# A change to a kernel

A Trainium2 kernel in Tile. Each change is traced through the code before it is run; then its result is given, and at the end why.

## The inputs

From the reference program:

~~~python
kernel_name = 'mk_sandwich_d1_jaxref_r8_e87f48'
~~~

The reference program's inputs, by name, type and shape:

~~~text
L0_attn_hidden_states: float32 [1, 2048, 256]
L0_attn_Wqkv_w: float32 [4096, 256]
L0_attn_Wqkv_b: float32 [4096]
L0_attn_lambda_q1: float32 [128]
L0_attn_lambda_k1: float32 [128]
L0_attn_lambda_q2: float32 [128]
L0_attn_lambda_k2: float32 [128]
L0_attn_subln_w: float32 [256]
L0_attn_out_w: float32 [256, 2048]
L0_attn_out_b: float32 [256]
L0_ffn_SU_ug: float32 [256]
L0_ffn_SU_dp: float32 [1024]
L0_ffn_Wscale_ug: float32 [2048]
L0_ffn_Wscale_dp: float32 [256]
L0_ffn_W_up: float32 [1024, 256]
L0_ffn_W_gate: float32 [1024, 256]
L0_ffn_W_down: float32 [256, 1024]
~~~

## The kernel

This version passes the check below.

~~~python
import math
from contextlib import ExitStack
import concourse.bass as bass
import concourse.tile as tile
from concourse import mybir
from concourse.bass import ts
from concourse.masks import make_causal_mask, make_identity
from concourse._compat import with_exitstack
F32 = mybir.dt.float32
AF = mybir.ActivationFunctionType
ALU = mybir.AluOpType
AX = mybir.AxisListType
PSUM = bass.MemoryType.PSUM
P = 128
S = 2048
HID = 256
H = 16
KV = 8
D = 128
NPAIR = H // 2
NG = KV // 2
INTER = 1024
NT = S // P
NB = S // 512
NFC = INTER // P
NS = S // 256
EPS = 1e-5
LAMBDA_INIT = 0.8 - 0.6 * math.exp(-0.3 * 1)
SCALE = D ** (-0.5)
LAG = 3
MASKED = -1e30
LOWEST = -3e38
C_QKB = 0
C_SUBLN = 24
C_SUUG = 26
C_SUDP = 28
C_WSUG = 36
NCOL = 52
@with_exitstack
def kernel_body(
    ctx: ExitStack,
    tc: tile.TileContext,
    x: bass.AP,
    wqkvT: bass.AP,
    vbias: bass.AP,
    lams: bass.AP,
    outwT: bass.AP,
    outb: bass.AP,
    cols: bass.AP,
    wscale_dp: bass.AP,
    wupT: bass.AP,
    wgateT: bass.AP,
    wdownT: bass.AP,
    had: bass.AP,
    out: bass.AP,
):
    nc = tc.nc
    const = ctx.enter_context(tc.tile_pool(name="const", bufs=1))
    ident = const.tile([P, P], F32, name="ident")
    make_identity(nc, ident)
    mask = const.tile([P, P], F32, name="mask")
    make_causal_mask(nc, mask, MASKED)
    mhalf = const.tile([P, 4], F32, name="mhalf")
    nc.gpsimd.memset(mhalf, -0.5)
    colv = const.tile([P, NCOL], F32, name="colv")
    hadm = const.tile([P, P], F32, name="hadm")
    outb_bc = const.tile([P, HID], F32, name="outb_bc")
    nlam = const.tile([P, 1], F32, name="nlam")
    acc = const.tile([P, NT, HID], F32, name="acc")
    def rstd_of(pool, src, n, tag):
        st = pool.tile([P, 4, 6], F32, tag="st" + tag, name="st" + tag)
        mv = pool.tile([P, 4, 2], F32, tag="mv" + tag, name="mv" + tag)
        for t in range(n):
            nc.vector.bn_stats(st[:, t, :], src[:, t, :])
            nc.vector.bn_aggr(mv[:, t, :], st[:, t, :])
        ve = pool.tile([P, 4], F32, tag="ve" + tag, name="ve" + tag)
        nc.vector.tensor_scalar(ve[:, :n], mv[:, :n, 1], EPS, None, ALU.add)
        rstd = pool.tile([P, 4], F32, tag="rs" + tag, name="rs" + tag)
        nc.gpsimd.tensor_tensor(rstd[:, :n], ve[:, :n], mhalf[:, :n], ALU.pow)
        return mv, rstd
    def normalise(dst, src, mv, rstd, t):
        nc.vector.tensor_scalar(
            dst, src, mv[:, t, 0:1], rstd[:, t : t + 1], ALU.subtract, ALU.mult
        )
    x4 = x.rearrange("(b t p) d -> b p t d", p=P, t=4)
    x2 = x.rearrange("(b t p) d -> b p t d", p=P, t=2)
    outv = out.rearrange("(b t p) d -> b p t d", p=P, t=2)
    with ExitStack() as actx:
        ep = actx.enter_context(tc.tile_pool(name="ep", bufs=3))
        op = actx.enter_context(tc.tile_pool(name="op", bufs=2))
        sm = actx.enter_context(tc.tile_pool(name="sm", bufs=4))
        wop = actx.enter_context(tc.tile_pool(name="wop", bufs=1))
        qkp = actx.enter_context(tc.tile_pool(name="qkp", bufs=1))
        dram = actx.enter_context(tc.tile_pool(name="dram", bufs=4, space=bass.MemoryType.DRAM))
        ps_s = actx.enter_context(tc.tile_pool(name="ps_s", bufs=3, space=PSUM))
        ps_o = actx.enter_context(tc.tile_pool(name="ps_o", bufs=2, space=PSUM))
        actx.enter_context(tc.manual_schedule())
        heads = [qkp.tile([P, S], F32, name=f"h{j}") for j in range(6)]
        qT, kT = heads[:4], heads[4:]
        vt = qkp.tile([P, NT, HID], F32, name="v")
        xstack = ExitStack()
        xtp = xstack.enter_context(tc.tile_pool(name="xtp", bufs=1, side="right"))
        xnT = xtp.tile([P, 2, S], F32, name="xnT")
        wsrc = wqkvT.rearrange("(c p) o -> p c o", p=P)
        loaded = {}
        def load_qkv(g, engine, pieces=1):
            wq = xtp.tile([P, 2, 1024], F32, tag="wq", name=f"wq_{g}")
            vb = xtp.tile([P, 256], F32, tag="vb", name=f"vb_{g}")
            step = 512 // pieces
            for lo in range(0, 512, step):
                engine.dma_start(
                    wq[:, :, lo : lo + step], wsrc[:, :, g * 512 + lo : g * 512 + lo + step]
                )
            for lo, at in ((512, 2048 + g * 256), (768, 3072 + g * 256)):
                engine.dma_start(wq[:, :, lo : lo + 256], wsrc[:, :, at : at + 256])
            nc.gpsimd.dma_start(vb, vbias[:, ts(g, 256)].to_broadcast([P, 256]))
            loaded[g] = wq, vb
        wos = {}
        def load_wo(g):
            wo = wop.tile([P, 2, 2, HID], F32, tag="wo", name=f"wo_{g}")
            nc.gpsimd.dma_start(
                wo.rearrange("p h c o -> p (h c) o"),
                outwT[ts(g, 512), :].rearrange("(k p) o -> p k o", p=P),
            )
            wos[g] = wo
        def scale_wo(g):
            for c in range(2):
                nc.vector.tensor_scalar(
                    wos[g][:, :, c, :],
                    wos[g][:, :, c, :],
                    colv[:, C_SUBLN + c : C_SUBLN + c + 1],
                    1.0 - LAMBDA_INIT,
                    ALU.mult,
                    ALU.mult,
                )
        def project_heads(g, nb, j2, both=True):
            wq, _ = loaded[g]
            cols4 = ts(nb, 512)
            pp = ps_s.tile([P, 1024], F32, tag="sc", name=f"pp_{g}_{nb}_{j2}")
            for h in range(2):
                j = 2 * j2 + h
                for c in range(2):
                    nc.tensor.matmul(
                        pp[:, ts(h, 512)],
                        lhsT=wq[:, c, ts(j, P)],
                        rhs=xnT[:, c, cols4],
                        start=(c == 0),
                        stop=(c == 1),
                    )
            for h in range(2):
                j = 2 * j2 + h
                col = g * 4 + j if j < 4 else H + g * 2 + j - 4
                bias = colv[:, C_QKB + col : C_QKB + col + 1]
                dst = heads[j][:, cols4]
                if h == 0 or not both:
                    nc.scalar.activation(dst, pp[:, ts(h, 512)], AF.Identity, bias=bias)
                else:
                    nc.vector.tensor_scalar(dst, pp[:, ts(h, 512)], bias, None, ALU.add)
        def project_values(g, nb):
            wq, vb = loaded[g]
            pp = ps_s.tile([P, 1024], F32, tag="sc", name=f"pv_{g}_{nb}")
            for t in range(4):
                for c in range(2):
                    nc.tensor.matmul(
                        pp[:, ts(t, 256)],
                        lhsT=xnT[:, c, ts(nb * 4 + t, P)],
                        rhs=wq[:, c, 768:1024],
                        start=(c == 0),
                        stop=(c == 1),
                    )
            nc.vector.tensor_tensor(
                vt[:, ts(nb, 4), :],
                pp.rearrange("p (t e) -> p t e", e=256),
                vb.unsqueeze(1).to_broadcast([P, 4, 256]),
                ALU.add,
            )
        class Unit:
            def __init__(self, g, i, ps):
                self.g, self.i, self.ps = g, i, ps
                self.np = len(ps)
                self.nk = i + 1
                self.L = self.nk * P
                self.ng = self.nk if self.np == 2 else (self.nk + 1) // 2
                self.n = f"{g}_{i}_{ps[0]}"
            def half(self, h):
                return [(h, 0), (h, 1)] if self.np == 2 else [(0, h)]
        def begin(u):
            u.es = [ep.tile([P, S], F32, tag=f"e{m}", name=f"e{m}_{u.n}", bufs=2 + m) for m in range(2)]
            u.mx = sm.tile([P, 4, 2], F32, tag="mx", name=f"mx_{u.n}")
            u.last = sm.tile([P, 4], F32, tag="last", name=f"last_{u.n}")
            u.nb = sm.tile([P, 4], F32, tag="nb", name=f"nb_{u.n}")
            u.d = sm.tile([P, 2, 2], F32, tag="d", name=f"d_{u.n}")
        def scores(u, half):
            for a, m in u.half(half):
                k0 = 2 * a + m
                p = u.ps[a]
                e = u.es[m][:, a * u.L : (a + 1) * u.L]
                nch = (u.L + 1023) // 1024
                best = LOWEST
                for c in range(nch):
                    w = min(1024, u.L - c * 1024)
                    sc = ps_s.tile([P, 1024], F32, tag="sc", name=f"sc_{u.n}_{k0}_{c}")
                    for lo in range(0, w, 512):
                        ww = min(512, w - lo)
                        nc.tensor.matmul(
                            sc[:, lo : lo + ww],
                            lhsT=qT[2 * p + m][:, ts(u.i, P)],
                            rhs=kT[m][:, c * 1024 + lo : c * 1024 + lo + ww],
                            start=True,
                            stop=True,
                        )
                    full = w if c < nch - 1 else w - P
                    if full:
                        nc.vector.tensor_scalar(
                            e[:, c * 1024 : c * 1024 + full],
                            sc[:, :full],
                            1.0,
                            best,
                            ALU.mult,
                            ALU.max,
                            accum_out=u.mx[:, k0, c : c + 1],
                        )
                        best = u.mx[:, k0, c : c + 1]
                    if c == nch - 1:
                        nc.vector.tensor_tensor_reduce(
                            e[:, u.L - P : u.L],
                            sc[:, full : full + P],
                            mask,
                            1.0,
                            best,
                            ALU.add,
                            ALU.max,
                            accum_out=u.last[:, k0 : k0 + 1],
                        )
            lo, hi = (2 * half, 2 * half + 2) if u.np == 2 else (half, half + 1)
            nc.vector.tensor_scalar(u.nb[:, lo:hi], u.last[:, lo:hi], -SCALE, None, ALU.mult)
        def exponentials(u, half):
            for a, m in u.half(half):
                e = u.es[m][:, a * u.L : (a + 1) * u.L]
                nc.scalar.activation(
                    e,
                    e,
                    AF.Exp,
                    bias=u.nb[:, 2 * a + m : 2 * a + m + 1],
                    scale=SCALE,
                    accum_out=u.d[:, a, m : m + 1],
                )
        def pad(u):
            if u.np == 1 and u.nk % 2:
                nc.gpsimd.memset(u.es[0][:, u.L : u.L + P], 0.0)
        def combine(u):
            d1, d2 = u.d[:, : u.np, 0], u.d[:, : u.np, 1]
            r2 = sm.tile([P, 2], F32, tag="r2", name=f"r2_{u.n}")
            nc.vector.reciprocal(r2[:, : u.np], d2)
            cf = sm.tile([P, 2], F32, tag="cf", name=f"cf_{u.n}")
            nc.vector.scalar_tensor_tensor(
                cf[:, : u.np], d1, nlam, r2[:, : u.np], ALU.mult, ALU.mult
            )
            u.ed = sm.tile([P, 2], F32, tag="ed", name=f"ed_{u.n}", bufs=8)
            for a in range(u.np):
                e0, e1 = (u.es[m][:, a * u.L : (a + 1) * u.L] for m in range(2))
                nc.vector.scalar_tensor_tensor(
                    e0, e1, cf[:, a : a + 1], e0, ALU.mult, ALU.add
                )
            turn(u)
            nc.vector.scalar_tensor_tensor(
                u.ed[:, : u.np], d1, EPS, d1, ALU.mult, ALU.mult
            )
        def turn(u):
            e, x = u.es
            ng = u.ng
            xv = x[:, : 256 * ng].rearrange("p (g a c r) -> p r g a c", a=4, g=ng, r=2)
            order = "p (r g a c) -> p r g a c" if u.np == 2 else "p (g r a c) -> p r g a c"
            ev = e[:, : 256 * ng].rearrange(order, g=ng, r=2, a=4)
            for r in range(2):
                nc.vector.transpose(xv[:, r], ev[:, r])
            dr = dram.tile([NT // 2, 4, 32, 4, 64], F32, tag="dr", name=f"dr_{u.n}")
            nc.sync.dma_start(
                dr[:ng].rearrange("g b q a w -> (b q) g (a w)"),
                x[:, : 256 * ng].rearrange("p (g w) -> p g w", g=ng),
            )
            u.pt = ep.tile([P, S], F32, tag="pt", name=f"pt_{u.n}")
            for a in range(4):
                nc.sync.dma_start(
                    u.pt[ts(a, 32), : 256 * ng].rearrange("p (k w) -> p k w", w=64),
                    dr[:ng, :, :, a, :].rearrange("g b q w -> q (g b) w"),
                )
        def values(u):
            po = ps_o.tile([P, 512], F32, tag="o", name=f"po_{u.n}")
            ptv = u.pt[:, : 256 * u.ng].rearrange("p (g q r) -> p g r q", q=P, r=2)
            for a in range(u.np):
                for kc in range(u.nk):
                    g, r = (kc, a) if u.np == 2 else (kc // 2, kc % 2)
                    nc.tensor.matmul(
                        po[:, ts(a, HID)],
                        lhsT=ptv[:, g, r, :],
                        rhs=vt[:, kc, :],
                        start=(kc == 0),
                        stop=(kc == u.i),
                    )
            u.osb = op.tile([P, 512], F32, tag="osb", name=f"osb_{u.n}")
            nc.scalar.copy(u.osb[:, : u.np * HID], po[:, : u.np * HID])
            junk = op.tile([P, HID], F32, tag="junk", name=f"junk_{u.n}", bufs=1)
            u.ss = sm.tile([P, 2], F32, tag="ss", name=f"ss_{u.n}")
            for a in range(u.np):
                nc.scalar.activation(
                    junk, u.osb[:, ts(a, HID)], AF.Square, accum_out=u.ss[:, a : a + 1]
                )
        def inverse(u):
            w = sm.tile([P, 2], F32, tag="u", name=f"u_{u.n}")
            nc.vector.scalar_tensor_tensor(
                w[:, : u.np], u.ss[:, : u.np], 1.0 / 256.0, u.ed[:, : u.np], ALU.mult, ALU.add
            )
            u.f = sm.tile([P, 2], F32, tag="f", name=f"f_{u.n}")
            nc.gpsimd.tensor_tensor(u.f[:, : u.np], w[:, : u.np], mhalf[:, : u.np], ALU.pow)
        def turn_out(u):
            pt = ps_o.tile([P, 512], F32, tag="o", name=f"pot_{u.n}")
            for c in range(2 * u.np):
                nc.tensor.transpose(pt[:, ts(c, P)], u.osb[:, ts(c, P)], ident)
            u.oT = op.tile([P, 512], F32, tag="oT", name=f"oT_{u.n}")
            nc.scalar.copy(u.oT[:, : u.np * HID], pt[:, : u.np * HID])
        def project_out(u):
            u.po = ps_o.tile([P, 512], F32, tag="o", name=f"pout_{u.n}")
            for a in range(u.np):
                for c in range(2):
                    nc.tensor.matmul(
                        u.po[:, ts(a, HID)],
                        lhsT=u.oT[:, ts(2 * a + c, P)],
                        rhs=wos[u.g][:, u.ps[a], c, :],
                        start=(c == 0),
                        stop=(c == 1),
                    )
        def accumulate(u):
            for a in range(u.np):
                before = outb_bc if u.g == 0 and u.ps[a] == 0 else acc[:, u.i, :]
                nc.vector.scalar_tensor_tensor(
                    acc[:, u.i, :], u.po[:, ts(a, HID)], u.f[:, a : a + 1], before, ALU.mult, ALU.add
                )
        pstack = ExitStack()
        xin = pstack.enter_context(tc.tile_pool(name="xin", bufs=3, side="right"))
        xsm = pstack.enter_context(tc.tile_pool(name="xsm", bufs=2, side="right"))
        xts = []
        for b in range(NB):
            xt = xin.tile([P, 4, HID], F32, tag="xt", name=f"xt_{b}")
            nc.sync.dma_start(xt, x4[b])
            xts.append(xt)
        nc.gpsimd.dma_start(colv, cols)
        load_qkv(0, nc.scalar, pieces=2)
        def norm_in(b):
            xt = xts[b]
            mv, rstd = rstd_of(xsm, xt, 4, "x")
            for t in range(4):
                normalise(xt[:, t, :], xt[:, t, :], mv, rstd, t)
        def turn_in(b):
            xt = xts[b]
            pst = ps_s.tile([P, 1024], F32, tag="sc", name=f"pst_{b}").rearrange(
                "p (c q) -> p c q", c=2
            )
            for t in range(4):
                for c in range(2):
                    nc.tensor.transpose(pst[:, c, ts(t, P)], xt[:, t, ts(c, P)], ident)
            nc.scalar.copy(xnT[:, 0, ts(b, 512)], pst[:, 0])
            nc.vector.tensor_copy(xnT[:, 1, ts(b, 512)], pst[:, 1])
        lt = xsm.tile([P, 4, D], F32, tag="lt", name="lt", bufs=1)
        def load_lambdas():
            nc.gpsimd.dma_start(
                lt.rearrange("p k d -> p (k d)"), lams.to_broadcast([P, 4 * D])
            )
            load_wo(0)
            nc.gpsimd.dma_start(outb_bc, outb.to_broadcast([P, HID]))
            nc.gpsimd.dma_start(hadm, had)
        def lambdas():
            ls = xsm.tile([P, 2], F32, tag="ls", name="ls", bufs=1)
            for k in range(2):
                nc.vector.tensor_mul(lt[:, 2 * k, :], lt[:, 2 * k, :], lt[:, 2 * k + 1, :])
            nc.vector.tensor_reduce(
                ls, lt.rearrange("p (k two) d -> p k two d", two=2)[:, :, 0, :], AX.X, ALU.add
            )
            le = xsm.tile([P, 2], F32, tag="le", name="le", bufs=1)
            nc.scalar.activation(le, ls, AF.Exp)
            nc.vector.scalar_tensor_tensor(
                nlam, le[:, 1:2], LAMBDA_INIT, le[:, 0:1], ALU.subtract, ALU.subtract
            )
            scale_wo(0)
        ffn = {}
        def load_ffn():
            xstack.close()
            ffw = actx.enter_context(tc.tile_pool(name="ffw", bufs=1, side="right"))
            ffn["up"] = ffw.tile([P, 2, INTER], F32, name="wup")
            ffn["gate"] = ffw.tile([P, 2, INTER], F32, name="wgate")
            ffn["down"] = ffw.tile([P, NFC, HID], F32, name="wdown")
            nc.gpsimd.dma_start(ffn["up"], wupT.rearrange("(c p) f -> p c f", p=P))
            nc.gpsimd.dma_start(ffn["gate"], wgateT.rearrange("(c p) f -> p c f", p=P))
            nc.gpsimd.dma_start(ffn["down"], wdownT.rearrange("(c p) o -> p c o", p=P))
            ffn["tmp_stack"] = ExitStack()
            ffn["tmp"] = ffn["tmp_stack"].enter_context(
                tc.tile_pool(name="fold", bufs=1, side="right")
            )
            ffn["wsd"] = ffn["tmp"].tile([P, HID], F32, name="wsd")
            nc.gpsimd.dma_start(ffn["wsd"], wscale_dp.to_broadcast([P, HID]))
        def mix_in(which):
            w = ffn[which]
            sd = ffn["tmp"].tile([P, 2, INTER], F32, tag="t0", name=f"sd_{which}")
            nc.vector.tensor_add(sd[:, 0, :], w[:, 0, :], w[:, 1, :])
            nc.vector.tensor_sub(sd[:, 1, :], w[:, 0, :], w[:, 1, :])
            ffn["mixed"] = sd
        def fold_in(which):
            w, sd = ffn[which], ffn["mixed"]
            for c in range(2):
                pf = ps_s.tile([P, 1024], F32, tag="sc", name=f"pf_{which}_{c}")
                for k in range(2):
                    nc.tensor.matmul(
                        pf[:, ts(k, 512)],
                        lhsT=hadm,
                        rhs=sd[:, c, ts(k, 512)],
                        start=True,
                        stop=True,
                    )
                nc.vector.tensor_scalar(
                    w[:, c, :],
                    pf,
                    colv[:, C_SUUG + c : C_SUUG + c + 1],
                    1.0 / 16.0,
                    ALU.mult,
                    ALU.mult,
                )
        def mix_down(n):
            h = 1 << n
            src = ffn["mixed"] if n else ffn["down"]
            bt = ffn["tmp"].tile([P, NFC, HID], F32, tag=f"t{n % 2}", name=f"bt{n}")
            sv = src.rearrange("p (g two h) o -> p g two (h o)", two=2, h=h)
            dv = bt.rearrange("p (g two h) o -> p g two (h o)", two=2, h=h)
            nc.vector.tensor_add(dv[:, :, 0, :], sv[:, :, 0, :], sv[:, :, 1, :])
            nc.vector.tensor_sub(dv[:, :, 1, :], sv[:, :, 0, :], sv[:, :, 1, :])
            ffn["mixed"] = bt
            if n == 2:
                nc.vector.tensor_scalar(ffn["wsd"], ffn["wsd"], 1.0 / 32.0, None, ALU.mult)
        def fold_down(q):
            src = ffn["mixed"]
            pf = ps_s.tile([P, 1024], F32, tag="sc", name=f"pfd_{q}")
            for k in range(2):
                nc.tensor.matmul(
                    pf[:, ts(k, 512)],
                    lhsT=hadm,
                    rhs=src[:, 4 * q + 2 * k : 4 * q + 2 * k + 2, :],
                    start=True,
                    stop=True,
                )
            for k in range(4):
                j = 4 * q + k
                nc.vector.scalar_tensor_tensor(
                    ffn["down"][:, j, :],
                    pf[:, ts(k, HID)],
                    colv[:, C_SUDP + j : C_SUDP + j + 1],
                    ffn["wsd"],
                    ALU.mult,
                    ALU.mult,
                )
        def open_ffn():
            ffn["tmp_stack"].close()
            ffn["p"] = actx.enter_context(tc.tile_pool(name="fp", bufs=3, side="right"))
        def load_x(b):
            ffn["xr", b] = ffn["p"].tile([P, 2, HID], F32, tag="xr", name=f"xr_{b}", bufs=2)
            nc.gpsimd.dma_start(ffn["xr", b], x2[b])
        def front1(b):
            ffn["ln", b] = rstd_of(ffn["p"], acc[:, ts(b, 2), :], 2, "a")
        def front2(b):
            y = acc[:, ts(b, 2), :]
            for t in range(2):
                normalise(y[:, t, :], y[:, t, :], *ffn["ln", b], t)
            nc.vector.tensor_add(y, ffn["xr", b], y)
            ffn["ln", b] = rstd_of(ffn["p"], y, 2, "b")
        def front3(b):
            for t in range(2):
                normalise(ffn["xr", b][:, t, :], acc[:, 2 * b + t, :], *ffn["ln", b], t)
        def turn_ffn(b):
            xr = ffn["xr", b]
            tx = ps_o.tile([P, 512], F32, tag="o", name=f"tx_{b}")
            for c in range(2):
                for t in range(2):
                    nc.tensor.transpose(tx[:, ts(2 * c + t, P)], xr[:, t, ts(c, P)], ident)
            xnT = ffn["p"].tile([P, 2, 256], F32, tag="fxnT", name=f"fxnT_{b}", bufs=2)
            nc.scalar.copy(xnT.rearrange("p c q -> p (c q)"), tx)
            ffn["xnT", b] = xnT
        def hidden(b, k):
            ps = ps_s.tile([P, 1024], F32, tag="sc", name=f"gu_{b}_{k}")
            xnT = ffn["xnT", b]
            for j in range(2):
                fc = 2 * k + j
                for n, which in enumerate(("gate", "up")):
                    for c in range(2):
                        nc.tensor.matmul(
                            ps[:, ts(2 * j + n, 256)],
                            lhsT=ffn[which][:, c, ts(fc, P)],
                            rhs=xnT[:, c, :],
                            start=(c == 0),
                            stop=(c == 1),
                        )
            for j in range(2):
                fc = 2 * k + j
                pg, pu = ps[:, ts(2 * j, 256)], ps[:, ts(2 * j + 1, 256)]
                wsu = colv[:, C_WSUG + fc : C_WSUG + fc + 1]
                wsg = colv[:, C_WSUG + NFC + fc : C_WSUG + NFC + fc + 1]
                hT = ffn["p"].tile([P, 256], F32, tag="hT", name=f"hT_{b}_{fc}", bufs=11)
                nc.scalar.activation(hT, pg, AF.Sigmoid, scale=wsg)
                nc.vector.scalar_tensor_tensor(hT, pg, wsg, hT, ALU.mult, ALU.mult)
                nc.vector.scalar_tensor_tensor(hT, pu, wsu, hT, ALU.mult, ALU.mult)
                ffn["hT", b, fc] = hT
        def back(b):
            pd = ps_o.tile([P, 2, HID], F32, tag="o", name=f"pd_{b}")
            for t in range(2):
                for fc in range(NFC):
                    nc.tensor.matmul(
                        pd[:, t, :],
                        lhsT=ffn["hT", b, fc][:, ts(t, P)],
                        rhs=ffn["down"][:, fc, :],
                        start=(fc == 0),
                        stop=(fc == NFC - 1),
                    )
            ffn["pd", b] = pd
        def finish1(b, lo=0, n=2):
            ffn["ln", b, lo] = rstd_of(ffn["p"], ffn["pd", b][:, lo : lo + n, :], n, "c")
        def finish2(b, lo=0, n=2):
            tag, bufs = ("xr", 2) if lo else ("y", 1)
            z = ffn["p"].tile([P, 2, HID], F32, tag=tag, name=f"y_{b}_{lo}", bufs=bufs)[:, :n, :]
            for t in range(n):
                normalise(z[:, t, :], ffn["pd", b][:, lo + t, :], *ffn["ln", b, lo], t)
            nc.vector.tensor_add(z, z, acc[:, 2 * b + lo : 2 * b + lo + n, :])
            nc.sync.dma_start(outv[b][:, lo : lo + n, :], z)
        def ffn_pieces():
            for b in range(NS - 1, -1, -1):
                prev, nxt = b + 1 < NS, b > 0
                if nxt:
                    load_x(b - 1)
                yield hidden(b, 0)
                if nxt:
                    front2(b - 1)
                if prev:
                    yield back(b + 1)
                    finish1(b + 1)
                yield hidden(b, 1)
                if nxt:
                    front3(b - 1)
                if prev:
                    finish2(b + 1)
                yield hidden(b, 2)
                if nxt:
                    turn_ffn(b - 1)
                    if b > 1:
                        front1(b - 2)
                yield hidden(b, 3)
            back(0)
            for lo in range(2):
                finish1(0, lo, 1)
                finish2(0, lo, 1)
        pieces = ffn_pieces()
        def ffn_piece():
            next(pieces, None)
        units = []
        for g in range(NG):
            short = [Unit(g, i, (0, 1)) for i in range(NT // 2)]
            long = [Unit(g, i, (p,)) for i in range(NT // 2, NT) for p in range(2)]
            if g == 0:
                units += short + long
            else:
                units += [
                    Unit(g, i, (p,)) for i in range(NT - 1, NT // 2 - 1, -1) for p in range(2)
                ] + short[::-1]
        place = {(u.g, u.i, u.ps[0]): k for k, u in enumerate(units)}
        before, mid, between, after = {}, {}, {}, {}
        def put(where, step, f, *args, **kw):
            where.setdefault(step, []).append(lambda: f(*args, **kw))
        def put_block(where, steps, g, nb, parts, both=True):
            for step, part in zip(steps, parts):
                if part == 3:
                    put(where, step, project_values, g, nb)
                else:
                    put(where, step, project_heads, g, nb, part, both=both)
        put(before, 0, norm_in, 0)
        put(before, 0, load_lambdas)
        put(before, 0, turn_in, 0)
        put_block(before, [0] * 2, 0, 0, [2, 0], both=False)
        put(before, 0, norm_in, 1)
        put(before, 0, turn_in, 1)
        put_block(before, [0] * 2, 0, 0, [1, 3], both=False)
        put(before, 0, norm_in, 2)
        put_block(mid, [0] * 2, 0, 1, [0, 1], both=False)
        put(between, 0, turn_in, 2)
        put_block(between, [0] * 2, 0, 1, [2, 3], both=False)
        put(between, 0, lambdas)
        put(mid, 1, norm_in, 3)
        put_block(mid, [1] * 2, 0, 2, [0, 1], both=False)
        put_block(between, [1, 1], 0, 2, [2, 3], both=False)
        put(mid, 2, turn_in, 3)
        put_block(between, [2, 3, 3, 4], 0, 3, range(4), both=False)
        put(after, 4, pstack.close)
        for g in range(1, NG):
            end = place[g, NT - 1, 0]
            put(after, end - 12, load_qkv, g, nc.sync)
            put(after, end + LAG, load_wo, g)
            put(mid, end + LAG + 1, scale_wo, g)
            if g == 1:
                for nb in range(3):
                    put_block(between, [end + 5 - 2 * nb, end + 6 - 2 * nb], g, nb, [0, 1])
                put_block(before, [end] * 2, g, 3, [0, 1])
                for nb in range(4):
                    put_block(before, [end], g, nb, [2])
                    put_block(after, [end + 2], g, nb, [3])
            else:
                put_block(between, [end - 5, end - 4, end - 4, end - 3], g, 3, range(4))
                put_block(between, [end - 3, end - 3, end - 2, end - 2], g, 2, range(4))
                put_block(between, [end - 2, end - 1, end - 1], g, 1, range(3))
                put_block(after, [end - 1, end], g, 1, [3])
                put_block(before, [end], g, 0, [2])
                put_block(between, [end, end + 1], g, 0, [0, 1])
                put_block(after, [end + 2], g, 0, [3])
        last = len(units)
        first = place[NG - 1, NT - 1, 0]
        put(after, first + 3, load_ffn)
        put(after, first + 5, mix_in, "up")
        put(after, first + 6, fold_in, "up")
        put(after, first + 6, mix_in, "gate")
        put(after, first + 7, fold_in, "gate")
        for n in range(3):
            put(after, first + 8 + n, mix_down, n)
        put(after, first + 11, fold_down, 0)
        put(after, first + 12, fold_down, 1)
        put(after, first + 12, open_ffn)
        put(after, first + 12, load_x, NS - 1)
        for j, part in enumerate((front1, front2, front3)):
            put(after, first + 14 + j, part, NS - 1)
        put(after, first + 16, front1, NS - 2)
        put(before, last - 5, turn_ffn, NS - 1)
        for where, step, count in (
            *((w, last - 4 + j, 1) for j in range(4) for w in (between, after)),
            *((w, last + j, 1) for j in range(LAG + 1) for w in (before, between)),
            (after, last + LAG + 1, 6 * NS),
        ):
            for _ in range(count):
                put(where, step, ffn_piece)
        at = lambda k: units[k] if 0 <= k < len(units) else None
        for step in range(len(units) + LAG + 2):
            for f in before.get(step, ()):
                f()
            new, mixed = at(step), at(step - 1)
            ripe, out1, out2 = at(step - LAG), at(step - LAG - 1), at(step - LAG - 2)
            if new:
                begin(new)
                scores(new, 0)
                exponentials(new, 0)
            if out1:
                inverse(out1)
            if out2:
                accumulate(out2)
            if mixed:
                combine(mixed)
            for f in mid.get(step, ()):
                f()
            if new:
                pad(new)
                scores(new, 1)
            if out1:
                turn_out(out1)
            for f in between.get(step, ()):
                f()
            if ripe:
                values(ripe)
            if new:
                exponentials(new, 1)
            if out1:
                project_out(out1)
            for f in after.get(step, ()):
                f()
def _hadamard(n):
    import numpy as np
    h = np.ones((1, 1), np.float32)
    while len(h) < n:
        h = np.block([[h, h], [h, -h]])
    return np.ascontiguousarray(h, dtype=np.float32)
def kernel(**inputs):
    import numpy as np
    import concourse.bacc as bacc
    from concourse.bass_utils import run_bass_kernel_spmd
    a = {k: np.asarray(v) for k, v in inputs.items()}
    at, ff = "L0_attn_", "L0_ffn_"
    def columns(v):
        return v.reshape(-1, P).T
    def row(*vs):
        return np.ascontiguousarray(np.concatenate([v.reshape(1, -1) for v in vs], axis=1))
    xin = a[at + "hidden_states"]
    qkvb = a[at + "Wqkv_b"]
    nqk = (H + KV) * D
    arrays = {
        "x": xin.reshape(S, HID),
        "wqkvT": a[at + "Wqkv_w"].T,
        "vbias": row(qkvb[nqk:]),
        "lams": row(*(a[at + "lambda_" + n] for n in ("q1", "k1", "q2", "k2"))),
        "outwT": a[at + "out_w"].T,
        "outb": row(a[at + "out_b"]),
        "cols": np.concatenate(
            [
                columns(v)
                for v in (
                    qkvb[:nqk],
                    a[at + "subln_w"],
                    a[ff + "SU_ug"],
                    a[ff + "SU_dp"],
                    a[ff + "Wscale_ug"],
                )
            ],
            axis=1,
        ),
        "wscale_dp": row(a[ff + "Wscale_dp"]),
        "wupT": a[ff + "W_up"].T,
        "wgateT": a[ff + "W_gate"].T,
        "wdownT": a[ff + "W_down"].T,
        "had": _hadamard(P),
    }
    nc = bacc.Bacc("TRN2", target_bir_lowering=False, num_devices=1)
    feeds, args = {}, []
    for name, v in arrays.items():
        v = np.ascontiguousarray(v)
        feeds[f"in_{name}"] = v
        args.append(
            nc.dram_tensor(f"in_{name}", v.shape, mybir.dt.from_np(v.dtype), kind="ExternalInput").ap()
        )
    args.append(nc.dram_tensor("out_0", (S, HID), F32, kind="ExternalOutput").ap())
    with tile.TileContext(nc) as tc:
        kernel_body(tc, *args)
    r = run_bass_kernel_spmd(nc, [feeds], core_ids=[0])
    return r.results[0]["out_0"].reshape(xin.shape)
~~~

## The check

Each version is built for the chip and then run in the instruction-level simulator with its race detector on. The run must end, and the outputs must be finite and agree with the reference within bounds. A version can fail by a data race, a semaphore race, a deadlock, NaN or inf, wrong values, a read of memory that it has not written, or a refusal by the build. The simulator fills memory that was never written with NaN and refuses most reads of bytes that still belong to an earlier tile. Tile gives a tile its slot at its first write; tiles of one tag take their slots in the order in which the code first writes them, while other ready work may be reordered; a deadlock over slots is found when the kernel is built. The race detector takes semaphore waits and drains, with what follows from them, as order. Queue order serves between TensorE's matmuls and transposes, except in the row-tile case below; on another engine it does not order a compute instruction's write after an earlier compute instruction's read, whatever the distance. It also counts as data races, when nothing orders them, two engines on one PSUM bank and 32-partition quadrant, reads included; two matmuls from different row tiles of one tiling mode into one bank and quadrant; and two Pool instructions in which different Q7 cores both read or both write the same 16 partitions, the cores being counted from each operand's start partition. A wait on an engine's compute instruction covers its earlier compute instructions. Most reads of SBUF or PSUM bytes last written under another tensor's name are refused, padding included.

## Change 1, to the kernel above

~~~diff
--- before.py
+++ after.py
@@ -58,12 +58,14 @@
     const = ctx.enter_context(tc.tile_pool(name="const", bufs=1))
     ident = const.tile([P, P], F32, name="ident")
     make_identity(nc, ident)
-    mask = const.tile([P, P], F32, name="mask")
-    make_causal_mask(nc, mask, MASKED)
+    hadm = const.tile([P, P], F32, name="hadm")
+    make_causal_mask(nc, hadm, MASKED)
+    mask = const.tile([P, 64], F32, name="mask")
+    for p in range(2):
+        nc.gpsimd.tensor_copy(mask[ts(p, 64), :], hadm[ts(p, 64), ts(p, 64)])
     mhalf = const.tile([P, 4], F32, name="mhalf")
     nc.gpsimd.memset(mhalf, -0.5)
     colv = const.tile([P, NCOL], F32, name="colv")
-    hadm = const.tile([P, P], F32, name="hadm")
     outb_bc = const.tile([P, HID], F32, name="outb_bc")
     nlam = const.tile([P, 1], F32, name="nlam")
     acc = const.tile([P, NT, HID], F32, name="acc")
@@ -95,8 +97,8 @@
         ps_s = actx.enter_context(tc.tile_pool(name="ps_s", bufs=3, space=PSUM))
         ps_o = actx.enter_context(tc.tile_pool(name="ps_o", bufs=2, space=PSUM))
         actx.enter_context(tc.manual_schedule())
-        heads = [qkp.tile([P, S], F32, name=f"h{j}") for j in range(6)]
-        qT, kT = heads[:4], heads[4:]
+        qT = [qkp.tile([P, NT, 2, 2, 64], F32, name=f"q{m}") for m in range(2)]
+        kT = [qkp.tile([P, S], F32, name=f"k{m}") for m in range(2)]
         vt = qkp.tile([P, NT, HID], F32, name="v")
         xstack = ExitStack()
         xtp = xstack.enter_context(tc.tile_pool(name="xtp", bufs=1, side="right"))
@@ -151,11 +153,16 @@
                 j = 2 * j2 + h
                 col = g * 4 + j if j < 4 else H + g * 2 + j - 4
                 bias = colv[:, C_QKB + col : C_QKB + col + 1]
-                dst = heads[j][:, cols4]
+                src = pp[:, ts(h, 512)]
+                if j < 4:
+                    dst = qT[h][:, ts(nb, 4), :, j2, :].rearrange("d t s q -> d (t s) q")
+                    src = src.rearrange("d (t q) -> d t q", q=64)
+                else:
+                    dst = kT[h][:, cols4]
                 if h == 0 or not both:
-                    nc.scalar.activation(dst, pp[:, ts(h, 512)], AF.Identity, bias=bias)
+                    nc.scalar.activation(dst, src, AF.Identity, bias=bias)
                 else:
-                    nc.vector.tensor_scalar(dst, pp[:, ts(h, 512)], bias, None, ALU.add)
+                    nc.vector.tensor_scalar(dst, src, bias, None, ALU.add)
         def project_values(g, nb):
             wq, vb = loaded[g]
             pp = ps_s.tile([P, 1024], F32, tag="sc", name=f"pv_{g}_{nb}")
@@ -175,15 +182,23 @@
                 ALU.add,
             )
         class Unit:
-            def __init__(self, g, i, ps):
-                self.g, self.i, self.ps = g, i, ps
-                self.np = len(ps)
+            def __init__(self, g, i, subs):
+                self.g, self.i, self.subs = g, i, subs
+                self.ns = len(subs)
                 self.nk = i + 1
-                self.L = self.nk * P
-                self.ng = self.nk if self.np == 2 else (self.nk + 1) // 2
-                self.n = f"{g}_{i}_{ps[0]}"
+                self.L = [i * P + 64 * (s + 1) for s in subs]
+                self.at = [a * self.nk * P for a in range(self.ns)]
+                self.ng = self.nk if self.ns == 2 else (self.nk + 1) // 2
+                self.n = f"{g}_{i}_{subs[0]}"
             def half(self, h):
-                return [(h, 0), (h, 1)] if self.np == 2 else [(0, h)]
+                return [(h, 0), (h, 1)] if self.ns == 2 else [(0, h)]
+            def part(self, m, a):
+                return self.es[m][:, self.at[a] : self.at[a] + self.L[a]]
+        def cuts(L):
+            if L % 512 == 64 and L > 64:
+                first = 320 if L == 576 else 704
+                return [first, L - first]
+            return [min(1024, L - c) for c in range(0, L, 1024)]
         def begin(u):
             u.es = [ep.tile([P, S], F32, tag=f"e{m}", name=f"e{m}_{u.n}", bufs=2 + m) for m in range(2)]
             u.mx = sm.tile([P, 4, 2], F32, tag="mx", name=f"mx_{u.n}")
@@ -193,26 +208,26 @@
         def scores(u, half):
             for a, m in u.half(half):
                 k0 = 2 * a + m
-                p = u.ps[a]
-                e = u.es[m][:, a * u.L : (a + 1) * u.L]
-                nch = (u.L + 1023) // 1024
+                L = u.L[a]
+                e = u.part(m, a)
                 best = LOWEST
-                for c in range(nch):
-                    w = min(1024, u.L - c * 1024)
+                at = 0
+                for c, w in enumerate(cuts(L)):
                     sc = ps_s.tile([P, 1024], F32, tag="sc", name=f"sc_{u.n}_{k0}_{c}")
                     for lo in range(0, w, 512):
                         ww = min(512, w - lo)
                         nc.tensor.matmul(
                             sc[:, lo : lo + ww],
-                            lhsT=qT[2 * p + m][:, ts(u.i, P)],
-                            rhs=kT[m][:, c * 1024 + lo : c * 1024 + lo + ww],
+                            lhsT=qT[m][:, u.i, u.subs[a]].rearrange("d p q -> d (p q)"),
+                            rhs=kT[m][:, at + lo : at + lo + ww],
                             start=True,
                             stop=True,
                         )
-                    full = w if c < nch - 1 else w - P
+                    ends = at + w == L
+                    full = w - 64 if ends else w
                     if full:
                         nc.vector.tensor_scalar(
-                            e[:, c * 1024 : c * 1024 + full],
+                            e[:, at : at + full],
                             sc[:, :full],
                             1.0,
                             best,
@@ -221,10 +236,10 @@
                             accum_out=u.mx[:, k0, c : c + 1],
                         )
                         best = u.mx[:, k0, c : c + 1]
-                    if c == nch - 1:
+                    if ends:
                         nc.vector.tensor_tensor_reduce(
-                            e[:, u.L - P : u.L],
-                            sc[:, full : full + P],
+                            e[:, L - 64 : L],
+                            sc[:, full : full + 64],
                             mask,
                             1.0,
                             best,
@@ -232,11 +247,12 @@
                             ALU.max,
                             accum_out=u.last[:, k0 : k0 + 1],
                         )
-            lo, hi = (2 * half, 2 * half + 2) if u.np == 2 else (half, half + 1)
+                    at += w
+            lo, hi = (2 * half, 2 * half + 2) if u.ns == 2 else (half, half + 1)
             nc.vector.tensor_scalar(u.nb[:, lo:hi], u.last[:, lo:hi], -SCALE, None, ALU.mult)
         def exponentials(u, half):
             for a, m in u.half(half):
-                e = u.es[m][:, a * u.L : (a + 1) * u.L]
+                e = u.part(m, a)
                 nc.scalar.activation(
                     e,
                     e,
@@ -246,31 +262,32 @@
                     accum_out=u.d[:, a, m : m + 1],
                 )
         def pad(u):
-            if u.np == 1 and u.nk % 2:
-                nc.gpsimd.memset(u.es[0][:, u.L : u.L + P], 0.0)
+            lo, hi = u.L[0], (u.at[1] if u.ns == 2 else 256 * u.ng)
+            if hi > lo:
+                nc.gpsimd.memset(u.es[0][:, lo:hi], 0.0)
         def combine(u):
-            d1, d2 = u.d[:, : u.np, 0], u.d[:, : u.np, 1]
+            d1, d2 = u.d[:, : u.ns, 0], u.d[:, : u.ns, 1]
             r2 = sm.tile([P, 2], F32, tag="r2", name=f"r2_{u.n}")
-            nc.vector.reciprocal(r2[:, : u.np], d2)
+            nc.vector.reciprocal(r2[:, : u.ns], d2)
             cf = sm.tile([P, 2], F32, tag="cf", name=f"cf_{u.n}")
             nc.vector.scalar_tensor_tensor(
-                cf[:, : u.np], d1, nlam, r2[:, : u.np], ALU.mult, ALU.mult
+                cf[:, : u.ns], d1, nlam, r2[:, : u.ns], ALU.mult, ALU.mult
             )
             u.ed = sm.tile([P, 2], F32, tag="ed", name=f"ed_{u.n}", bufs=8)
-            for a in range(u.np):
-                e0, e1 = (u.es[m][:, a * u.L : (a + 1) * u.L] for m in range(2))
+            for a in range(u.ns):
+                e0, e1 = u.part(0, a), u.part(1, a)
                 nc.vector.scalar_tensor_tensor(
                     e0, e1, cf[:, a : a + 1], e0, ALU.mult, ALU.add
                 )
             turn(u)
             nc.vector.scalar_tensor_tensor(
-                u.ed[:, : u.np], d1, EPS, d1, ALU.mult, ALU.mult
+                u.ed[:, : u.ns], d1, EPS, d1, ALU.mult, ALU.mult
             )
         def turn(u):
             e, x = u.es
             ng = u.ng
             xv = x[:, : 256 * ng].rearrange("p (g a c r) -> p r g a c", a=4, g=ng, r=2)
-            order = "p (r g a c) -> p r g a c" if u.np == 2 else "p (g r a c) -> p r g a c"
+            order = "p (r g a c) -> p r g a c" if u.ns == 2 else "p (g r a c) -> p r g a c"
             ev = e[:, : 256 * ng].rearrange(order, g=ng, r=2, a=4)
             for r in range(2):
                 nc.vector.transpose(xv[:, r], ev[:, r])
@@ -286,56 +303,73 @@
                     dr[:ng, :, :, a, :].rearrange("g b q w -> q (g b) w"),
                 )
         def values(u):
-            po = ps_o.tile([P, 512], F32, tag="o", name=f"po_{u.n}")
+            u.po = ps_o.tile([P, 512], F32, tag="o", name=f"po_{u.n}")
             ptv = u.pt[:, : 256 * u.ng].rearrange("p (g q r) -> p g r q", q=P, r=2)
-            for a in range(u.np):
+            for a in range(u.ns):
                 for kc in range(u.nk):
-                    g, r = (kc, a) if u.np == 2 else (kc // 2, kc % 2)
+                    g, r = (kc, a) if u.ns == 2 else (kc // 2, kc % 2)
                     nc.tensor.matmul(
-                        po[:, ts(a, HID)],
+                        u.po[:, ts(a, HID)],
                         lhsT=ptv[:, g, r, :],
                         rhs=vt[:, kc, :],
                         start=(kc == 0),
                         stop=(kc == u.i),
                     )
-            u.osb = op.tile([P, 512], F32, tag="osb", name=f"osb_{u.n}")
-            nc.scalar.copy(u.osb[:, : u.np * HID], po[:, : u.np * HID])
             junk = op.tile([P, HID], F32, tag="junk", name=f"junk_{u.n}", bufs=1)
             u.ss = sm.tile([P, 2], F32, tag="ss", name=f"ss_{u.n}")
-            for a in range(u.np):
+            for a in range(u.ns):
                 nc.scalar.activation(
-                    junk, u.osb[:, ts(a, HID)], AF.Square, accum_out=u.ss[:, a : a + 1]
+                    junk, u.po[:, ts(a, HID)], AF.Square, accum_out=u.ss[:, a : a + 1]
                 )
         def inverse(u):
             w = sm.tile([P, 2], F32, tag="u", name=f"u_{u.n}")
             nc.vector.scalar_tensor_tensor(
-                w[:, : u.np], u.ss[:, : u.np], 1.0 / 256.0, u.ed[:, : u.np], ALU.mult, ALU.add
+                w[:, : u.ns], u.ss[:, : u.ns], 1.0 / 256.0, u.ed[:, : u.ns], ALU.mult, ALU.add
             )
             u.f = sm.tile([P, 2], F32, tag="f", name=f"f_{u.n}")
-            nc.gpsimd.tensor_tensor(u.f[:, : u.np], w[:, : u.np], mhalf[:, : u.np], ALU.pow)
+            nc.gpsimd.tensor_tensor(u.f[:, : u.ns], w[:, : u.ns], mhalf[:, : u.ns], ALU.pow)
+        def scale_out(u):
+            u.osb = op.tile([P, 512], F32, tag="osb", name=f"osb_{u.n}")
+            for a in range(u.ns):
+                nc.scalar.activation(
+                    u.osb[:, ts(a, HID)], u.po[:, ts(a, HID)], AF.Copy, scale=u.f[:, a : a + 1]
+                )
+        turned = {}
         def turn_out(u):
-            pt = ps_o.tile([P, 512], F32, tag="o", name=f"pot_{u.n}")
-            for c in range(2 * u.np):
-                nc.tensor.transpose(pt[:, ts(c, P)], u.osb[:, ts(c, P)], ident)
-            u.oT = op.tile([P, 512], F32, tag="oT", name=f"oT_{u.n}")
-            nc.scalar.copy(u.oT[:, : u.np * HID], pt[:, : u.np * HID])
+            if (u.g, u.i) not in turned:
+                turned[u.g, u.i] = op.tile([P, 2, 2, P], F32, tag="oT", name=f"oT_{u.g}_{u.i}"), []
+            oT, have = turned[u.g, u.i]
+            pt = ps_o.tile([P, 512], F32, tag="o", name=f"pot_{u.n}")[:, : u.ns * HID].rearrange(
+                "d (c p s q) -> d c p s q", c=2, p=2, q=64
+            )
+            for a in range(u.ns):
+                for c in range(2):
+                    nc.tensor.transpose(
+                        pt[:, c, :, a, :], u.osb[:, a * HID + c * P : a * HID + (c + 1) * P], ident
+                    )
+            lo = 64 * u.subs[0]
+            nc.scalar.copy(
+                oT[:, :, :, lo : lo + 64 * u.ns].rearrange("d c p q -> d (c p) q"),
+                pt.rearrange("d c p s q -> d (c p) (s q)"),
+            )
+            have += u.subs
+        def complete(u):
+            return u and (u.g, u.i) in turned and len(turned[u.g, u.i][1]) == 2
         def project_out(u):
-            u.po = ps_o.tile([P, 512], F32, tag="o", name=f"pout_{u.n}")
-            for a in range(u.np):
+            oT, _ = turned[u.g, u.i]
+            u.pout = ps_o.tile([P, 512], F32, tag="o", name=f"pout_{u.n}")
+            for p in range(2):
                 for c in range(2):
                     nc.tensor.matmul(
-                        u.po[:, ts(a, HID)],
-                        lhsT=u.oT[:, ts(2 * a + c, P)],
-                        rhs=wos[u.g][:, u.ps[a], c, :],
-                        start=(c == 0),
-                        stop=(c == 1),
+                        u.pout[:, :HID],
+                        lhsT=oT[:, c, p, :],
+                        rhs=wos[u.g][:, p, c, :],
+                        start=(p == 0 and c == 0),
+                        stop=(p == 1 and c == 1),
                     )
         def accumulate(u):
-            for a in range(u.np):
-                before = outb_bc if u.g == 0 and u.ps[a] == 0 else acc[:, u.i, :]
-                nc.vector.scalar_tensor_tensor(
-                    acc[:, u.i, :], u.po[:, ts(a, HID)], u.f[:, a : a + 1], before, ALU.mult, ALU.add
-                )
+            before = acc[:, u.i, :] if u.g else outb_bc
+            nc.vector.tensor_add(acc[:, u.i, :], u.pout[:, :HID], before)
         pstack = ExitStack()
         xin = pstack.enter_context(tc.tile_pool(name="xin", bufs=3, side="right"))
         xsm = pstack.enter_context(tc.tile_pool(name="xsm", bufs=2, side="right"))
@@ -475,7 +509,7 @@
                 normalise(ffn["xr", b][:, t, :], acc[:, 2 * b + t, :], *ffn["ln", b], t)
         def turn_ffn(b):
             xr = ffn["xr", b]
-            tx = ps_o.tile([P, 512], F32, tag="o", name=f"tx_{b}")
+            tx = ps_s.tile([P, 1024], F32, tag="sc", name=f"tx_{b}")[:, :512]
             for c in range(2):
                 for t in range(2):
                     nc.tensor.transpose(tx[:, ts(2 * c + t, P)], xr[:, t, ts(c, P)], ident)
@@ -507,7 +541,7 @@
                 nc.vector.scalar_tensor_tensor(hT, pu, wsu, hT, ALU.mult, ALU.mult)
                 ffn["hT", b, fc] = hT
         def back(b):
-            pd = ps_o.tile([P, 2, HID], F32, tag="o", name=f"pd_{b}")
+            pd = ps_s.tile([P, 2, 512], F32, tag="sc", name=f"pd_{b}")[:, :, :HID]
             for t in range(2):
                 for fc in range(NFC):
                     nc.tensor.matmul(
@@ -538,11 +572,10 @@
                 if prev:
                     yield back(b + 1)
                     finish1(b + 1)
+                    finish2(b + 1)
                 yield hidden(b, 1)
                 if nxt:
                     front3(b - 1)
-                if prev:
-                    finish2(b + 1)
                 yield hidden(b, 2)
                 if nxt:
                     turn_ffn(b - 1)
@@ -559,14 +592,10 @@
         units = []
         for g in range(NG):
             short = [Unit(g, i, (0, 1)) for i in range(NT // 2)]
-            long = [Unit(g, i, (p,)) for i in range(NT // 2, NT) for p in range(2)]
-            if g == 0:
-                units += short + long
-            else:
-                units += [
-                    Unit(g, i, (p,)) for i in range(NT - 1, NT // 2 - 1, -1) for p in range(2)
-                ] + short[::-1]
-        place = {(u.g, u.i, u.ps[0]): k for k, u in enumerate(units)}
+            rows = range(NT // 2, NT) if g == 0 else range(NT - 1, NT // 2 - 1, -1)
+            long = [Unit(g, i, (h,)) for i in rows for h in range(2)]
+            units += short + long if g == 0 else long + short[::-1]
+        place = {(u.g, u.i, u.subs[0]): k for k, u in enumerate(units)}
         before, mid, between, after = {}, {}, {}, {}
         def put(where, step, f, *args, **kw):
             where.setdefault(step, []).append(lambda: f(*args, **kw))
@@ -650,7 +679,8 @@
                 exponentials(new, 0)
             if out1:
                 inverse(out1)
-            if out2:
+                scale_out(out1)
+            if out2 and hasattr(out2, "pout"):
                 accumulate(out2)
             if mixed:
                 combine(mixed)
@@ -667,7 +697,7 @@
                 values(ripe)
             if new:
                 exponentials(new, 1)
-            if out1:
+            if complete(out1):
                 project_out(out1)
             for f in after.get(step, ()):
                 f()
~~~

### Trace

1. Hunks in order.
- Constants: `hadm` first holds the causal mask; new `mask` [128,64] is copied from its two diagonal blocks on GpSimd.
- `qT` becomes two tiles [P,NT,2,2,64] (tile, half s, pair p, query); `kT` two tiles [P,S].
- `project_heads`: strided `dst` into `qT[h]`, `src` split by 64.
- `Unit`: splits by query half (`subs`), per-part `L`, `at`; new `cuts`.
- `scores`, `exponentials`, `combine`: use `part`, and `scores` a 64-wide mask; `pad` uses `L` and `at`; `turn` only has `ns` for `np`.
- `values`: `u.po` stays in PSUM (tag "o"), Square reads it; new `scale_out` evacuates it a step later.
- `turn_out`: transposes into strided `pt[:, c, :, a, :]`; `oT` shared per (g,i).
- `project_out`, `accumulate`: one group of four matmuls, once per (g,i).
- `tx`, `pd` move from "o" to "sc"; `finish2` moves up.
- Unit list and main loop: `scale_out`, `complete`, `hasattr`.

2. Mask. Operands start at partitions 0 and 64, input and output alike. Row p·64+q receives `hadm[p·64+q, p·64+k]`, the 64×64 triangle, matching partition (pair, query). `dma_start(hadm, had)` is traced later on the same tile, so Tile orders it after both copies. Do the two Pool copies collide? Counted from each start partition, cores 0–3 serve both: copy 0 reads `hadm` partitions 0–63, copy 1 reads 64–127, writes likewise disjoint. Against `make_causal_mask`, which wrote partitions 64–127 counted from partition 0, copy 1 is a read after write, for which Tile places a wait. The body of `make_causal_mask` is not printed.

3. Projection layout. For j<4, j = 2·j2+h, so pair j2, map h: `qT[h][:, ts(nb,4), :, j2, :]`. Strides are t 256, s 128, so `(t s)` merges into 8 steps of 128; `src` is [128,8,64] in token order. `lhsT = qT[m][:, i, s]` merges `(p q)` into 128 contiguous columns. Total bytes are 4×8 KiB as before.

4. `cuts`. L=64 gives [64], `full` = 0, only the masked reduce with `best` = LOWEST. L=576 gives [320,256]; L=1088 gives [704,384]; L=1600 gives [704,896]; L=1216 gives [1024,192]; L=1152 gives [1024,128]; L=2048 gives [1024,1024]. At most two chunks, within `mx[P,4,2]`, each ≤1024, matmuls ≤512 starting on bank edges. The last 64 columns are keys i·128+64s onward, the queries' own block.

5. `pad`. Short unit i=3: L=[448,512], at=[0,512]; memset 448:512, and `turn` reads 0:1024, all written. Long i=8, s=0: nk=9, ng=5, L=1088, memset 1088:1280; s=1: 1152:1280. Long i=15, s=1: L=2048=hi, no memset. `x` = `es[1]` is fully overwritten by the transposes before its DMA. No unwritten read.

6. Tag "o", two slots, first writes in code order. Per step: `pot(out1)`, `po(ripe)`, `pout(out1)` if complete. `po(ripe)` now lives until `scale_out` in the next step; `pout` lives until `accumulate` in the next step. Short units, step s: at the start `po(s-4)` and `pout(s-5)` hold both slots. `scale_out(out1)` frees the first, `accumulate(out2)` the second; both are traced before `turn_out`. `pot(s-4)` takes one, `po(s-3)` the other, and `pout(s-4)` needs the release of `pot`, the scalar copy in `turn_out`, traced earlier and needed for `oT` anyway. First trips: step 3 has `po(0)` only; step 4 has `pot(0)`, `po(1)`, `pout(0)`. No slot waits on a later instruction.

7. Is `hasattr(out2, "pout")` right? `project_out` runs at step k+4, `accumulate` at k+5. For long pairs, h=0 leaves `have` at length 1, so no projection; h=1 makes it 2, projects, accumulates once. Pairs are adjacent in the list. `before` is `outb_bc` once per i in group 0. Tag "oT" has two slots: each tile is read by `project_out` in the step of its last write. `wos` timing: last g−1 unit is end−1, projected at end+3, before `put(after, end + LAG, load_wo, g)`; first g projection is at end+5, after `scale_wo` at end+4.

8. Scale. `u.f` is per partition (pair, query), applied before the transpose; `AF.Copy` with a pointer `scale` reads PSUM, writes SBUF. The Trainium skill, "ScalarE activation tables: per-element evaluation and per-set limits", says Copy gets special operand handling in the back end but also that scale may be a per-partition pointer; it names no ban. Whether the builder accepts it is not shown.

9. Transposes into `pt`. For ns=1 the slice `pt[:, c, :, 0, :]` has p stride 64: contiguous 128 columns. For ns=2 strides are c 256, p 128, s 64, so the output is two runs of 64 fp32, 128 apart, inside one bank. The Trainium skill, "PSUM — Partial Sum Buffer", restricts stepped transpose outputs for 1- and 2-byte elements; these are fp32, and it notes that strided outputs address only their own columns. The four transposes cover columns 0–63/128–191, 256–319/384–447, 64–127/192–255, 320–383/448–511: disjoint, each an overwrite, all 512 written. The copy merges `(c p)` (256, 128) and `(s q)` (64, 1); `oT` strides c 256, p 128 merge too. Token order s·64+q matches `acc` rows.

10. `project_out`: four matmuls into `pout[:, :HID]`, `start` on the first only, contraction d over (c,p) with `wos[:, p, c, :]`. One group in its own bank. Only VectorE reads it; only ScalarE reads `po`.

11. FFN on "sc", three slots. `pd` [P,2,512] puts t=0 in bank 0 and t=1 in bank 1, 4 KiB like the tag. Order for b: `gu(b,0)`, `pd(b+1)`, then `finish1`, `finish2` in the next piece, before `gu(b,1)`. During overlap `back` runs at step last−2 (`after`): piece order is h(7,0..3) over last−4, last−3, h(6,0) `between` last−2, `back(7)` `after` last−2. Then step last−1 traces scores tiles while `pd(7)` is held until `between`; two slots rotate. If the slots rotate by tag order, the third tile after `pd` would need its slot: unit last−1 is i=0, with `sc` tiles two in half 0 and two in half 1, four before `finish1(7)`. With a free pool the two other slots serve, each freed by its own vector reduce traced earlier; Tile allocates from the free pool, so the cycle does not form. This is the tightest point.

12. `acc` readiness is unchanged: units complete at the same steps for short rows; `front1(7)` at first+14 needs rows 14, 15, accumulated at first+6 and first+8. SBUF: `mask` shrinks, `oT` is 2 KiB as before.

13. No fault is certain. The riskiest accesses are the held `pd(7)` on "sc" across four score tiles, closed by each `sc` being released by its own `tensor_tensor_reduce`, and the strided transpose output `pt[:, c, :, a, :]`, closed by disjoint fp32 runs inside one bank; a builder refusal there or a slot deadlock remains possible. The version is expected to pass.

Verdict before the run: it passes the check (chance of passing: 62 in 100).

### Result

The version passed the check.

## Why change 1 passed

A near version deadlocked:

~~~text
DeadlockException: Deadlock detected!
Tile tx_6_8038 (needed by I-8039, InstMatmult from kernel.py::515) is waiting for a slot of tag 'o' of pool 'ps_o' (bufs=2); all of that tag's slots are held by po_3_5_0_8014, pout_3_6_0_8033.
If the tiles on a line above must be live at the same time, raise bufs= for their tag or give some of them another tag.
  line 759, in kernel: with tile.TileContext(nc) as tc:
~~~

From that version to this one:

~~~diff
--- before.py
+++ after.py
@@ -510,5 +510,5 @@
         def turn_ffn(b):
             xr = ffn["xr", b]
-            tx = ps_o.tile([P, 512], F32, tag="o", name=f"tx_{b}")
+            tx = ps_s.tile([P, 1024], F32, tag="sc", name=f"tx_{b}")[:, :512]
             for c in range(2):
                 for t in range(2):
@@ -542,5 +542,5 @@
                 ffn["hT", b, fc] = hT
         def back(b):
-            pd = ps_o.tile([P, 2, HID], F32, tag="o", name=f"pd_{b}")
+            pd = ps_s.tile([P, 2, 512], F32, tag="sc", name=f"pd_{b}")[:, :, :HID]
             for t in range(2):
                 for fc in range(NFC):
@@ -573,9 +573,8 @@
                     yield back(b + 1)
                     finish1(b + 1)
+                    finish2(b + 1)
                 yield hidden(b, 1)
                 if nxt:
                     front3(b - 1)
-                if prev:
-                    finish2(b + 1)
                 yield hidden(b, 2)
                 if nxt:
~~~

The tightest place is tag "o" of `ps_o`, which has two slots. The change removes the early copy of `po` into `osb`, so `u.po` stays in PSUM until `scale_out` in the next step, and `u.pout` stays until `accumulate`. At a step boundary in a run of short units both slots are held, and only `scale_out(out1)` and `accumulate(out2)`, traced at the head of the next step, free them.

The near version still drew `tx` from "o". `turn_ffn(b - 1)` with b = 7 runs in the `after` list of step last−3, behind `values` of unit (3,5) and `project_out` of unit (3,6). The message names those holders, `po_3_5_0_8014` and `pout_3_6_0_8033`, and the waiter `tx_6_8038`. Their releasing readers are traced after the transposes into `tx`, likely queued behind the wait under `tc.manual_schedule()`. The rule comes from the message: tiles live together may not outnumber `bufs`. The kernel before the change also had `tx` on "o", but `nc.scalar.copy(u.osb...)` freed `po` inside `values`.

`tx = ps_s.tile([P, 1024], F32, tag="sc", ...)` closes this: three slots, short-lived tiles. `pd` moves too; on "o" it would likely block the same way (not run). Moving `finish2(b + 1)` up shortens the life of `pd`; its necessity is not run. The pass settles nothing about the chip.

The trace in hindsight. The forecast was right. Step 6 decided it by counting both "o" slots held across a step; step 11 checked "sc" but never asked why `tx` left "o".

Step 7: "first g projection is at end+5" holds: it speaks of the output projection, the reader of `wos`; unit end+1 is the first to complete a row of group g, so its `project_out` runs at end+5.

Step 12: "accumulated at first+6 and first+8" holds: row 15 at first+6, row 14 at first+8.

Steps 2, 8, 9 and 11 rested on unprinted builder behaviour. The result settles, for build and simulator, the pointer `scale` on `AF.Copy`, the strided `pt[:, c, :, a, :]` output and the held `pd`.

To carry over. When a change delays the evacuation of a PSUM tile into a later step, count the slots of its tag held at each point of the schedule, including where side work such as `turn_ffn` or `back` first writes a tile of the same tag.
